# Top-2 mixture-of-experts layer, gated linear attention, and the experts again

A Trainium2 kernel in raw Bass, and a series of changes to it. Each change is traced through the code, then its result is given.

A `Plan` lists the steps once, and each engine runs its own part of every step in that order, with hand-placed semaphores between engines. For each of two expert layers the tokens are normalised and routed to two of eight experts, and Pool scatters their rows into `rows_d`; `slots` turns the expert counts into 71 tiles of 128 rows, and filler rows pad the tails. SP fetches each tile into XG, PE multiplies by the expert's weights, and Pool scatters the results to `y_d` by YIDX, after which `combine` handles each token tile using the weights in W12. The shared expert runs as units of TH, HH and HL buffers, where HL is the low part of a split that either Vector or Pool computes. PSUM banks are handed over by a full and a free semaphore each, and most SBUF work buffers share one tensor, MEM.

## The inputs

The reference program's inputs, by name, type and shape:

~~~text
L0_attn_x: float32 [4, 1024, 256]
L0_attn_Wq: float32 [256, 256]
L0_attn_Wk: float32 [256, 256]
L0_attn_Wv: float32 [256, 256]
L0_attn_Wg: float32 [256, 16]
L0_attn_bg: float32 [16]
L0_attn_Wo: float32 [256, 256]
L0_attn_bo: float32 [256]
L0_ffn_gate_w: float32 [8, 256]
L0_ffn_w_gate: float32 [8, 256, 176]
L0_ffn_w_up: float32 [8, 256, 176]
L0_ffn_w_down: float32 [8, 176, 256]
L0_ffn_shgate_w: float32 [256]
L0_ffn_shw_gate: float32 [256, 352]
L0_ffn_shw_up: float32 [256, 352]
L0_ffn_shw_down: float32 [352, 256]
~~~

## The kernel

This version passes the check below. Parts that the changes do not touch are left out, as marked.

~~~python
import concourse.bass as bass
from concourse import mybir
from collections import namedtuple
from contextlib import ExitStack
import numpy as np
F32 = mybir.dt.float32
F32R = mybir.dt.float32r
U32 = mybir.dt.uint32
I32 = mybir.dt.int32
ALU = mybir.AluOpType
ACT = mybir.ActivationFunctionType
AX = mybir.AxisListType
B, L, D = 4, 1024, 256
HEADS, DH = 16, 16
E, HE, HS = 8, 176, 352
P = 128
KD = D // P
GT = 4
GN = GT * P
NT = B * L // P
NG = NT // GT
CB = L // P
NR = E + 2
VW = DH + 2
QKV = 3 * D + HEADS
LN_EPS, DEN_EPS = 1e-5, 1e-6
BETA_MIN, BETA_MAX = 0.8, 0.9995
SLOTS = 2 * NT + E - 1
ROWS = B * L
ES = ROWS + P
RW = D + 2
PADS = 2 * E - 1
HALF = GN // 2
HJ = (P, P, HS - 2 * P)
REST = HE - P
DUP = 64
ROUND = 12582912.0
C_ID = 0
C_IOTA = C_ID + P
C_HALF = C_IOTA + P
C_FIRST = C_HALF + GT
C_CAUSAL = C_FIRST
C_ONES = C_CAUSAL + P
C_BLOCK = C_ONES + P
C_ROPE = C_BLOCK + 8 * VW
C_PAR = C_ROPE + CB * 16
C_TOK = C_PAR + 2
C_OWN = C_TOK + NT + PADS
C_EXP = C_OWN + GT
C_ROW = C_EXP + 2 * P
C_ALL = C_ROW + E
def constants():
    c = np.zeros((P, C_ALL), np.float32)
    p = np.arange(P)
    c[:, C_ID:C_ID + P] = np.eye(P)
    c[:, C_IOTA:C_IOTA + P] = np.arange(P)
    c[:, C_HALF:C_HALF + GT] = -0.5
    c[:, C_CAUSAL:C_CAUSAL + P] = p[:, None] <= p[None, :]
    c[:, C_ONES:C_ONES + P] = 1.0
    c[:, C_BLOCK:C_BLOCK + 8 * VW] = (p[:, None] // DH) == (np.arange(8 * VW)[None, :] // VW)
    half = DH // 2
    inv = (np.float32(1.0) / np.float32(10000.0) ** (np.arange(half, dtype=np.float32) / np.float32(half))).astype(np.float32)
    ang = (np.arange(L, dtype=np.float32)[:, None] * inv[None, :]).astype(np.float32)
    tab = np.concatenate([np.cos(ang), np.sin(ang)], 1).astype(np.float32)
    c[:, C_ROPE:C_ROPE + CB * 16] = tab.reshape(CB, P, 16).transpose(1, 0, 2).reshape(P, CB * 16)
    c[:, C_PAR] = (p // DH) % 2 == 0
    c[:, C_PAR + 1] = (p // DH) % 2 == 1
    c[:, C_TOK:C_TOK + NT + PADS] = 2 * (np.arange(NT + PADS)[None, :] * P + p[:, None])
    c[:, C_OWN:C_OWN + GT] = (p[:, None] // 32) == np.arange(GT)[None, :]
    c[:, C_ROW:C_ROW + E] = np.arange(E) * ES - 1
    for q in range(P):
        if q % 32 < HEADS:
            h = q % 32
            c[q, C_EXP + h * DH:C_EXP + (h + 1) * DH] = 1.0
    return c
def bc(ap, axis, n):
    v = ap.unsqueeze(axis)
    s = list(v.shape)
    s[axis] = n
    return v.broadcast_to(s)
Use = namedtuple("Use", "bank n full")
Norm = namedtuple("Norm", "kind g f slot before xn used")
RINGS = {"feed": dict(T=(0, 1, 2), GU=(3, 4, 5), PY=(6, 7)),
         "experts": dict(T=(0, 1, 2, 3, 4), G=(5, 6, 7)),
         "attend": dict(T=(5, 6, 7), O=(4,), W=(0,), D=(1,))}
AHEAD = 2
LAG = 3
SLOT_OF = ((0, 1, 2, 0, 1, 2, 0, 1), (0, 2, 1, 3, 4, 0, 2, 1))
A_SLOT = (0, 2)
YGD = 4
def getr(table, key):
    return table.setdefault(key, [])
class Plan:
    def __init__(self):
        self.steps, self.at, self.norms = [], {}, []
        self.uses, self.fulls = [0] * 8, [0] * 8
        self.turn = {}
        self.phase = "feed"
        self.slot_last = {}
        self.units, self.units_by, self.low, self.low_on = 0, {}, [], "dve"
        self.pending, self.unit_key, self.rs, self.xn_turn, self.xn_last = [], [], {}, {}, {}
        self.stage()
    def take(self, key, kind="T"):
        ring = RINGS[self.phase][kind]
        k = self.turn.get((self.phase, kind), 0)
        self.turn[self.phase, kind] = k + 1
        b = ring[k % len(ring)]
        self.at[key] = Use(b, self.uses[b], self.fulls[b])
        self.uses[b] += 1
        self.fulls[b] += kind not in ("PY", "O")
    def add(self, name, *a):
        self.steps.append((name, a))
# ... lines 113 to 120 left out
    def xt(self, r, k):
        self.take(("xt", r, k))
        self.add("xt", r, k)
        self.add("xt_low", r, k)
    def rout(self, r):
        self.take(("rout", r))
        self.add("rout", r)
        self.add("top", r)
    def before(self, f, g):
        r = getr(self.rs, (f, g))
        slot = SLOT_OF[f][g]
        return [lambda: (r.append(self.norm("F", g, f, slot, ("gu", f, g, 1, 2))), self.add("stats", r[0])),
                lambda: self.add("scale", r[0], 0), lambda: self.add("scale", r[0], 1)]
    def route(self, f, g):
        r = getr(self.rs, (f, g))
        return ([lambda: self.xt(r[0], 0), lambda: self.xt(r[0], 1), lambda: self.rout(r[0]), lambda: self.add("weights", r[0]),
                 lambda: (self.take(("rank", r[0])), self.add("rank", r[0])), lambda: self.add("place", r[0])]
                + [lambda c=c: self.add("scatter", r[0], c) for c in range(GT)])
    def shared(self, f, g):
        return [lambda hf=hf, j=j: self.unit(f, g, hf, j) for hf in range(2) for j in range(3)]
# ... lines 141 to 159 left out
    def flush(self):
        if self.pending:
            self.add("hidden", self.pending[-1][4], self.pending[-1][3])
        while self.pending:
            self.down()
    def table(self, f, between):
# ... lines 166 to 168 left out
        self.take(("count", f))
        self.add("count", f)
        self.low_on = "dve"
        for s in between[:1]:
            s()
        self.add("slots", f)
        for s in between[1:]:
            s()
        self.flush()
        self.low_on = "dve"
    def experts(self, f):
        self.phase = "experts"
        self.units_by[f] = self.units
        for j in range(4):
            self.add("fetch", f, j)
        self.xg(f, 0)
        self.xg(f, 1)
        for j in range(SLOTS + 3):
            if j < SLOTS:
                self.take(("g", f, j), "G")
                self.add("expert_up", f, j)
            if 0 <= j - 1 < SLOTS:
                self.take(("ht", f, j - 1))
                self.add("expert_turn", f, j - 1)
            if 0 <= j - 2 < SLOTS:
                self.take(("y", f, j - 2))
                self.add("expert_down", f, j - 2)
            if j + 2 < SLOTS:
                self.xg(f, j + 2)
            if j + 4 < SLOTS:
                self.add("fetch", f, j + 4)
    def xg(self, f, j):
        self.take(("xg", f, j))
        self.add("expert_x", f, j)
    def stage(self):
        self.add("load", 0)
        self.add("load", 1)
        pieces = list(range(NP))
        def prepare():
            if pieces:
                k = pieces.pop(0)
                self.add("split", k)
                if k + 2 < NP:
                    self.add("load", k + 2)
        head = [self.before(0, g) for g in range(3)]
        way = [self.route(0, g) for g in range(2)]
        for s in head[0] + head[1][:1]:
            s()
        prepare()
        for s in way[0][:2] + head[1][1:] + head[2][:1]:
            s()
        prepare()
        for s in way[0][2:] + way[1][:2] + head[2][1:] + way[1][2:5]:
            s()
        for g in range(NG - 2):
            self.feed(0, g, self.shared(0, g), prepare)
        while pieces:
            prepare()
        self.table(0, self.shared(0, NG - 2))
        self.experts(0)
        self.phase = "feed"
        self.attention(self.shared(0, NG - 1))
        self.phase = "feed"
        for g in range(NG - 2):
            self.feed(1, g, self.shared(1, g) if g < 3 else [], lambda: None)
        self.table(1, self.shared(1, 3))
        self.experts(1)
        self.phase = "feed"
        rest = [s for g in range(4, NG) for s in self.shared(1, g)]
        n = len(rest)
        done = 0
        for i in range(YGD - 1):
            self.add("collect", 1, i)
        for i in range(NT):
            if i + YGD - 1 < NT:
                self.add("collect", 1, i + YGD - 1)
            self.add("combine", 1, i)
            while done * NT < (i + 1) * n and done < n:
                rest[done]()
                done += 1
            if i % GT == GT - 1 and i // GT < 4:
                self.add("store", i // GT)
        self.flush()
        for g in range(4, NG):
            self.add("store", g)
    def feed(self, f, g, units, between):
        before = self.before(f, g + 3) if g + 3 < NG else [lambda: None] * 3
        route = self.route(f, g + 2) if g + 2 < NG else [lambda: None] * 10
# ... lines 257 to 264 left out
    def attention(self, fill):
        early, late, end = {}, {}, {}
        def put(where, tick, step):
            where.setdefault(tick, []).append(step)
# ... lines 269 to 312 left out
        put(late, NT + 1, route[1][4])
        fill = list(fill)
        self.low_on = "dve"
        for n in range(-10, NT + 2):
            if n == -2:
                for s in fill:
                    s()
                fill = []
                self.flush()
                self.low_on = "dve"
                self.phase = "attend"
            if fill:
                fill.pop(0)()
            self.chunk(n, early.get(n, []), late.get(n, []), end.get(n, []))
    def beta(self, r, g):
        self.take(("beta", g))
        self.add("beta", r, g)
    def decay(self, g):
        self.take(("decay", g))
        self.add("decay", g)
    def chunk(self, n, early, late, end):
        here, new, old = 0 <= n < NT, 0 <= n + AHEAD < NT, 0 <= n - 1 < NT
        if 0 <= n - 2 < NT:
# ... lines 336 to 385 left out
NP = 2 + E // 2 + E // 2 + KD
def run(plan, parts):
    for name, a in plan.steps:
        if name in parts:
            parts[name](*a)
def build(nc, x_d, wq_d, wk_d, wv_d, wg_d, bg_d, wo_d, bo_d, gw_d, eg_d, eu_d, ed_d, sgw_d, sg_d, su_d, sd_d, c_d, rows_d, y_d, out_d):
# ... lines 392 to 394 left out
    with ctx:
        def sb(name, shape, dt=F32):
            return ctx.enter_context(nc.sbuf_tensor(name, shape, dt))
        def sem(name):
            return ctx.enter_context(nc.semaphore(name))
        X = sb("X", [P, NT, D])
        CN = sb("CN", [P, C_ALL])
        SGU = [sb(f"SGU{k}", [P, 2, KD, HS], F32R) for k in "hl"]
        SD = [sb(f"SD{k}", [P, 3, D], F32R) for k in "hl"]
        EGU = [sb(f"EGU{k}", [P, E, KD, 2 * HE], F32R) for k in "hl"]
        ED = [sb(f"ED{k}", [P, E, D], F32R) for k in "hl"]
        ER = sb("ER", [P, E, D], F32R)
        WP = [sb(f"WP{k}", [P, KD, QKV], F32R) for k in "hl"]
        WO = sb("WO", [P, KD, D])
        R32 = sb("R32", [P, KD, NR])
        WR = sb("WR", [P, KD, 2 * NR], F32R)
        BO = sb("BO", [P, D])
        HBG = sb("HBG", [HEADS, 1])
        ST = sb("ST", [P, GT, 6])
        MV = sb("MV", [P, GT, 2])
        VE = sb("VE", [P, GT])
        NM = sb("NM", [P, GT])
        RS = sb("RS", [P, GT])
        NB = sb("NB", [P, GT])
        LG = sb("LG", [P, GT, NR])
        TOP = sb("TOP", [P, GT, 8])
        IDX = sb("IDX", [P, GT, 8], U32)
        TOPI = sb("TOPI", [P, 2, GT])
        GAP = sb("GAP", [P, GT])
        GTH = sb("GTH", [P, GT])
        SGT = sb("SGT", [P, GT])
        W12 = sb("W12", [P, 2, NT])
        SGC = sb("SGC", [P, NT])
        POSU = sb("POSU", [P, 2, NT], U32)
        POS = sb("POS", [P, 2, GT])
        EJ = sb("EJ", [P, SLOTS + 1])
        YIDX = sb("YIDX", [P, 8], U32)
        EID = sb("EID", [1, SLOTS + 1], I32)
        SRC = sb("SRC", [1, SLOTS + 1], I32)
        NEI = sb("NEI", [1, E], I32)
        SLOTW, ZN = 2 * KD * GN, 10 * KD * GN
        ZH = ZN + 3 * GT * RW
        ZT = ZH + 2 * GT * D
        SIZE = ZT + 1536 + 480
        with nc.sbuf_tensor("MEMR", [P, SIZE], F32R) as MEMR:
            pass
        MEM = sb("MEM", [P, SIZE])
        def zone(a, b):
            top = [a]
            def part(n, dt=F32):
                x = top[0]
                top[0] += n
                assert top[0] <= b, (top, b)
                return MEM[:, x:x + n] if dt == F32 else MEMR[:, x:x + n]
            return part
        part = zone(0, ZN)
        XT = [[part(KD * GN, F32R).rearrange("p (k n) -> p k n", k=KD) for _ in range(2)] for _ in range(5)]
        part = zone(ZN, ZH)
        XN = [part(GT * RW).rearrange("p (c d) -> p c d", c=GT) for _ in range(3)]
        part = zone(ZH, ZT)
        HH = [part(HALF, F32R) for _ in range(3)]
        HL = [part(HALF, F32R) for _ in range(3)]
        TH = [part(HALF) for _ in range(2)]
        part = zone(3 * SLOTW, ZN)
        STG = [part(1408) for _ in range(2)]
        part = zone(ZT, ZT + 1536)
        CMPE = part((SLOTS + 1) * E).rearrange("p (j e) -> p j e", e=E)
        TILES, CUM, LEAP = (part(E) for _ in range(3))
        SRCF = part(SLOTS + 1)[0:1, :]
        FILL = part(RW + PADS - 1)
        part = zone(ZT + 1536, SIZE)
        HOT = part(2 * GT * E).rearrange("p (k t e) -> p k t e", k=2, e=E)
        TMP = part(2 * GT * E).rearrange("p (k t e) -> p k t e", k=2, e=E)
        MX, PB = (part(GT * E).rearrange("p (t e) -> p t e", e=E) for _ in range(2))
        RUN = part((NT + 1) * E).rearrange("p (t e) -> p t e", e=E)
        part = zone(ZN, SIZE)
        XG = [part(RW) for _ in range(4)]
        YS = [part(D) for _ in range(3)]
        TE = [part(HE) for _ in range(2)]
        H = [part(2 * P) for _ in range(2)]
        XGR, HTR = ([[part(D, F32R).rearrange("p (k t) -> p k t", k=2) for _ in range(2)] for _ in range(2)] for _ in range(2))
# ... lines 476 to 478 left out
        RC, RT = part(2 * D), part(2 * D)
        QK = [part(2 * D) for _ in range(2)]
        VA = [part(HEADS * VW).rearrange("p (h d) -> p h d", d=VW) for _ in range(3)]
        YG1 = [part(2 * D) for _ in range(2)]
        part = zone(ZT, ZT + 1536)
        QT, KT = ([part(2 * P).rearrange("p (a t) -> p a t", a=2) for _ in range(2)] for _ in range(2))
        BT, DP = part(P), part(P)
        EN = part(GT)
        IDEC = [part(GT * HEADS).rearrange("p (c h) -> p c h", c=GT) for _ in range(2)]
        PT = [part(2 * GT).rearrange("p (a c) -> p a c", a=2) for _ in range(3)]
        DN, RD = part(HEADS), part(HEADS)
        part = zone(ZH - GT * RW, ZH)
        QM = [part(4 * P).rearrange("p (a o t) -> p a o t", a=2, o=2) for _ in range(2)]
        part = zone(SLOTW, 2 * SLOTW)
        AM = [part(8 * P).rearrange("p (b i t) -> p b i t", b=2, i=4) for _ in range(2)]
        part = zone(ZH, ZT)
        U = [part(16 * VW).rearrange("p (a n) -> p a n", a=2) for _ in range(B)]
        DS = part(16 * VW).rearrange("p (a n) -> p a n", a=2)
        Y = part(D).rearrange("p (h d) -> p h d", d=DH)
        YT = part(D).rearrange("p (k t) -> p k t", k=KD)
        PSA = ctx.enter_context(nc.psum_tensor("PSA", [P, 8 * 512], F32))
        PS = [PSA[:, k * 512:(k + 1) * 512] for k in range(8)]
        SCORES = PSA[:, 0:4 * 512].rearrange("p (b i t) -> p b i t", b=4, i=4)
        ident = CN[:, C_ID:C_ID + P]
        causal = CN[:, C_CAUSAL:C_CAUSAL + P]
        ones = CN[:, C_ONES:C_ONES + P]
        iota = CN[:, C_IOTA:C_IOTA + P]
        tok = CN[:, C_TOK:C_TOK + NT + PADS]
        rope = CN[:, C_ROPE:C_ROPE + CB * 16].rearrange("p (t c) -> p t c", c=16)
        block2 = bc(CN[:, C_BLOCK:C_BLOCK + 8 * VW], 1, 2)
        s_full = [sem(f"bank{k}_full") for k in range(8)]
        s_free = [sem(f"bank{k}_free") for k in range(8)]
        s_const, s_tables, s_small, s_bo, s_wo = (sem(n) for n in ("const_loaded", "tables_loaded", "router_loaded", "bo_loaded", "wo_loaded"))
        s_x = [sem(f"x{g}_loaded") for g in range(NG)]
        s_stage = [sem(f"stage{k}_loaded") for k in range(2)]
        s_whi = sem("weight_high")
        s_wlo = [sem(f"stage{k}_split") for k in range(2)]
# ... lines 516 to 534 left out
        def fresh(eng, key):
            u = at[key]
            if u.n > 0:
                eng.wait_ge(s_free[u.bank], u.n)
            return PS[u.bank]
        def ready(eng, key):
            u = at[key]
            eng.wait_ge(s_full[u.bank], u.full + 1)
            return PS[u.bank]
        def taken(eng, key):
            u = at[key]
            eng.wait_ge(s_free[u.bank], u.n + 1)
        def full(key):
            return s_full[at[key].bank]
        def free(key):
            return s_free[at[key].bank]
        def shaped(ap, like):
            s = like.shape
            if len(s) == 2:
# ... lines 554 to 599 left out
        def high_by(k):
            return sum(splits[:k])
        def low_by(k):
            return sum(splits[k % 2:k + 1:2])
        DVE_PIECES = (0, 1)
        def low_engine(k, i):
            return "dve" if k in DVE_PIECES or pieces[k][1][i][3] is ER else "pool"
        def stored(r, k):
            return 128 * sum(n.kind == "F" and n.xn == k for n in norms[:r])
        first_unit = min(i for i, k in enumerate(units) if k[1] == 1)
        def f_end(f):
            return 1 + max(i for i, n in enumerate(norms) if n.kind == "F" and n.f == f)
        norm_a = {n.g: i for i, n in enumerate(norms) if n.kind == "A"}
        def routed(r):
            return sum(n.kind == "F" for n in norms[:r])
        def lows(engine, m):
            return plan.low[:m].count(engine)
        def low_done(eng, m):
            eng.wait_ge(s_hl if plan.low[m] == "pool" else s_hv, lows(plan.low[m], m) + 1)
        def y_stores(f, k):
            per = len(range(k, SLOTS, 3))
            return 16 * per * (f + 1)
        @block.sync
        def _(sp):
            sp.dma_start(X[:, 0:GT, :], x_view[:, 0]).then_inc(s_x[0], 16)
            sp.dma_start(CN[:, 0:C_FIRST], c_d[:, 0:C_FIRST]).then_inc(s_const, 16)
            def load(k):
                if k >= 2:
                    sp.wait_ge(s_wlo[k % 2], low_by(k - 2))
                stage = STG[k % 2]
                for item in pieces[k][0]:
# ... lines 631 to 634 left out
                    else:
                        rows, a, b, t, src = item
                        dst = stage[0:rows, a:b]
                        if t:
                            dst = dst.rearrange("p (t n) -> p t n", t=t)
                    sp.dma_start(dst, src).then_inc(s_stage[k % 2], 16)
                g = k + 1
                if g < NG:
                    sp.dma_start(X[:, g * GT:(g + 1) * GT, :], x_view[:, g]).then_inc(s_x[g], 16)
                if k == 1:
                    sp.dma_start(CN[:, C_FIRST:C_ALL], c_d[:, C_FIRST:C_ALL]).then_inc(s_tables, 16)
                if k == NP - 1:
                    sp.dma_start(BO[:, :], bo_d.rearrange("(a n) -> a n", a=1).broadcast_to([P, D])).then_inc(s_bo, 16)
                    sp.dma_start(WO[:, :, :], wo_d.rearrange("(k p) n -> p k n", p=P)).then_inc(s_wo, 16)
            def slots(f):
                sp.wait_ge(s_blank, f + 1)
                for w in range(E - 1):
                    sp.dma_start(rows_d[f][E * ES + w * P:E * ES + (w + 1) * P, :], FILL[:, E + w:E + w + RW]).then_inc(s_fill, 16)
                sp.wait_ge(s_ends, f + 1)
                ends = [sp.value_load(NEI[0:1, e:e + 1], min_val=e * ES, max_val=e * ES + ROWS) for e in range(E)]
                for e, end in enumerate(ends):
                    sp.dma_start(rows_d[f][bass.ds(end, P), :], FILL[:, e:e + RW]).then_inc(s_fill, 16)
            def fetch(f, j):
                if j == 0:
                    sp.wait_ge(s_slots, f + 1)
                    sp.wait_ge(s_fill, 16 * PADS * (f + 1))
                    for k in range(3):
                        sp.wait_ge(s_xst[k], stored(f_end(f), k))
                    sp.wait_ge(s_dn, plan.units_by[f])
                    for k in range(KD):
                        taken(sp, ("xt", f_end(f) - 1, k))
                if j >= 4:
                    ready(sp, ("xg", f, j - 4))
                    sp.wait_ge(s_yidx, f * SLOTS + j - 3)
                row = sp.value_load(SRC[0:1, j:j + 1], min_val=0, max_val=E * ES + (E - 2) * P)
                sp.dma_start(XG[j % 4], rows_d[f][bass.ds(row, P), :]).then_inc(s_fetch[j % 4], 16)
            def collect(f, i):
                if i == 0 and f == 1:
                    for k in range(3):
                        sp.wait_ge(s_ys[k], y_stores(1, k))
                if i == 0 and f == 0:
                    for k in range(3):
                        sp.wait_ge(s_ys[k], y_stores(0, k))
                ring = len(s_yg[f])
                if i >= ring:
                    sp.wait_ge(s_cmb, NT * f + i - ring + 1)
                sp.dma_start((YG1, YG2)[f][i % ring], y_view[f][:, i, :]).then_inc(s_yg[f][i % ring], 16)
            def store(g):
                sp.wait_ge(s_out, g + 1)
                sp.dma_start(o_view[:, g], X[:, g * GT:(g + 1) * GT, :]).then_inc(s_store, 16)
            run(plan, {"load": load, "slots": slots, "fetch": fetch, "collect": collect, "store": store})
            sp.wait_ge(s_store, 16 * NG)
        @block.gpsimd
        def _(pool):
            pool.wait_ge(s_prep, 1)
            with nc.allow_non_contiguous_dma("router columns"):
# ... lines 691 to 693 left out
                pool.dma_start(HBG[:, :], bg_d.rearrange("(p a) -> p a", a=1)).then_inc(s_small, 16)
            nc.gpsimd.memset(ER[:, :, :].bitcast(F32), 0.0).then_inc(s_clear, 1)
            pool.wait_ge(s_const, 16)
            def split(k):
                stage = STG[k % 2]
                for i, (rows, a, b, W, which) in enumerate(pieces[k][1]):
# ... lines 700 to 702 left out
                    pool.wait_ge(s_whi, high_by(k) + i + 2)
                    nc.gpsimd.tensor_tensor(lo, stage[0:rows, a:b], hi.bitcast(F32), ALU.subtract).then_inc(s_wlo[k % 2], 1)
            def stats(r):
                pool.wait_ge(s_var, r + 1)
                if r > 0:
                    pool.wait_ge(s_xn, r)
                nc.gpsimd.tensor_tensor(RS[:, :], VE[:, :], CN[:, C_HALF:C_HALF + GT], ALU.pow).then_inc(s_pow, 1)
                pool.wait_ge(s_pow, r + 1)
                nc.gpsimd.tensor_tensor(NB[:, :], NM[:, :], RS[:, :], ALU.mult).then_inc(s_rstd, 1)
            def bias(i):
                if i == 0:
                    pool.wait_ge(s_bo, 16)
                if i % GT == 0:
                    pool.wait_ge(s_xn, norm_a[i // GT] + 1)
                nc.gpsimd.tensor_tensor(X[:, i, :], X[:, i, :], BO[:, :], ALU.add).then_inc(s_boa, 1)
            def place(r):
                n = norms[r]
                pool.wait_ge(s_xn, r + 1)
                pool.wait_ge(s_pos, routed(r) + 1)
            def scatter(r, c):
                n = norms[r]
                i = n.g * GT + c
                for k in range(2):
                    pool.indirect_dma_start(out=rows_d[n.f], out_offset=bass.IndirectOffsetOnAxis(ap=POSU[:, k, i:i + 1], axis=0),
                                            in_=XN[n.xn][:, c, :], in_offset=None).then_inc(s_xst[n.xn], 16)
            def blank(f):
                nc.gpsimd.memset(FILL, 0.0).then_inc(s_zero, 1)
                pool.wait_ge(s_zero, f + 1)
                nc.gpsimd.tensor_copy(FILL[:, D + 1:D + 1 + PADS], tok[:, NT:NT + PADS]).then_inc(s_blank, 1)
            def hidden(m, j):
                h = HJ[j]
                if plan.low[m] != "pool":
                    return
                pool.wait_ge(s_hh, m + 1)
                if m >= 3:
                    pool.wait_ge(s_dn, m - 2)
                nc.gpsimd.tensor_tensor(HL[m % 3][0:h, :], TH[m % 2][0:h, :], HH[m % 3][0:h, :].bitcast(F32), ALU.subtract).then_inc(s_hl, 1)
            def expert_x(f, j):
                if j == 0:
                    pool.wait_ge(s_dn, plan.units_by[f])
                    for k in range(3):
                        pool.wait_ge(s_xst[k], stored(f_end(f), k))
                    for k in range(2):
                        h = nc.gpsimd.memset(H[k][:, :], 0.0)
                    h.then_inc(s_pads, 1)
                    pool.wait_ge(s_slots, f + 1)
                pool.wait_ge(s_fetch[j % 4], 16 * (f * len(range(j % 4, SLOTS, 4)) + j // 4 + 1))
                x = XG[j % 4]
                nc.gpsimd.tensor_scalar(YIDX[:, j % 8:j % 8 + 1], x[:, D:D + 1], EJ[:, j:j + 1], x[:, D + 1:D + 2], ALU.is_equal, ALU.add).then_inc(s_yidx, 1)
            def expert_down(f, j):
                taken(pool, ("y", f, j))
                pool.wait_ge(s_yidx, f * SLOTS + j + 1)
                pool.indirect_dma_start(out=y_d[f], out_offset=bass.IndirectOffsetOnAxis(ap=YIDX[:, j % 8:j % 8 + 1], axis=0),
                                        in_=YS[j % 3], in_offset=None).then_inc(s_ys[j % 3], 16)
            def attend_start():
                for k in range(3):
                    pool.wait_ge(s_ys[k], y_stores(0, k))
                for k in range(3):
                    nc.gpsimd.memset(VA[k][:, :, :], 1.0)
                nc.gpsimd.memset(BT[:, :], 0.0).then_inc(s_start, 1)
            def proj(n):
                taken(pool, ("qk", n))
                nc.gpsimd.tensor_tensor(RC, RC, RT, ALU.add).then_inc(s_ro, 1)
            def scale_v(n):
                va = VA[n % 3]
# ... lines 768 to 771 left out
                nc.gpsimd.tensor_tensor(va[:, :, 0:DH], va[:, :, 0:DH], bc(idec, 2, DH), ALU.mult)
                nc.gpsimd.tensor_copy(va[:, :, DH], idec).then_inc(s_va, 1)
            def state(n):
                taken(pool, ("ds", n))
                u = U[n % B]
                if n < B:
                    nc.gpsimd.tensor_tensor(u, DS, block2, ALU.mult).then_inc(s_u, 1)
                else:
                    g = n // B - 1
                    pool.wait_ge(s_av, 2 * n + 1)
                    nc.gpsimd.tensor_tensor(u, u, bc(PT[g % 3][:, :, n % B], 2, 8 * VW), ALU.mult)
                    nc.gpsimd.tensor_tensor(DS, DS, block2, ALU.mult).then_inc(s_dsm, 1)
                    pool.wait_ge(s_dsm, n - B + 1)
                    nc.gpsimd.tensor_tensor(u, u, DS, ALU.add).then_inc(s_u, 1)
            run(plan, {"split": split, "stats": stats, "bias": bias, "place": place, "scatter": scatter, "blank": blank, "hidden": hidden, "expert_x": expert_x, "expert_down": expert_down, "attend_start": attend_start,
                       "proj": proj, "scale_v": scale_v, "state": state})
        @block.scalar
        def _(act):
# ... lines 790 to 823 left out
            def gate_up(f, g, slot, hf, j, m):
                h = HJ[j]
                t = ready(act, ("gu", f, g, hf, j))
                if f == 1 and m == first_unit:
                    ready(act, ("wo", NT - 1))
                if m >= 2:
                    low_done(act, m - 2)
                a(TH[m % 2][0:h, :], t[0:h, 0:HALF], ACT.Silu).then_inc(s_th, 1)
            def hidden(m, j):
                h = HJ[j]
                taken(act, units[m])
                if m >= 3:
                    act.wait_ge(s_dn, m - 2)
                a(HH[m % 3][0:h, :], TH[m % 2][0:h, :], ACT.Copy).then_inc(s_hh, 1)
            def expert_x(f, j):
                t = ready(act, ("xg", f, j))
                if j >= 2:
                    ready(act, ("g", f, j - 2))
                a(XGR[j % 2][0][:, :, :], t[:, 0:D].rearrange("p (k t) -> p k t", k=KD), ACT.Copy).then_inc(s_xgh, 1)
            def expert_up(f, j):
                t = ready(act, ("g", f, j))
                if j >= 2:
                    taken(act, ("g", f, j - 2))
                a(TE[j % 2], t[:, 0:HE], ACT.Silu).then_inc(s_te, 1)
# ... lines 848 to 894 left out
            def state(n):
                t = ready(act, ("ds", n))
                if n > 0:
                    act.wait_ge(s_u, n)
                a(DS, t[:, 0:16 * VW].rearrange("p (a n) -> p a n", a=2), ACT.Copy).then_inc(free(("ds", n)), 1)
            def wo_turn(n):
                t = ready(act, ("wo_turn", n))
# ... lines 902 to 908 left out
        def _(dve):
# ... lines 910 to 915 left out
            def settle():
                dve.drain()
# ... lines 918 to 925 left out
            def stats(r):
# ... lines 927 to 939 left out
                v.tensor_scalar(VE[:, :], MV[:, :, 1], LN_EPS, None, ALU.add)
                v.tensor_scalar(NM[:, :], MV[:, :, 0], -1.0, None, ALU.mult).then_inc(s_var, 1)
            def tile_stats(g, c):
                settle()
# ... lines 944 to 948 left out
                dve.wait_ge(s_xh, r * KD + k + 1)
                t = PS[at["xt", r, k].bank]
                v.tensor_tensor(XT[n.slot][1][:, k, :], t[:, :], XT[n.slot][0][:, k, :].bitcast(F32), ALU.subtract).then_inc(free(("xt", r, k)), 1)
            def top(r):
                n = norms[r]
                tiles = slice(n.g * GT, (n.g + 1) * GT)
                t = ready(dve, ("rout", r))[:, 0:GT * 2 * NR].rearrange("p (c a e) -> p c a e", c=GT, a=2)
                if r == 0:
                    dve.wait_ge(s_const, 16)
                    dve.wait_ge(s_tables, 16)
                v.tensor_copy(LG[:, :, :], t[:, :, 1, :])
                settle()
                v.tensor_tensor(LG[:, :, :], t[:, :, 0, :], LG[:, :, :], ALU.add).then_inc(free(("rout", r)), 1)
                settle()
                for c in range(GT):
                    v.max(TOP[:, c, :], LG[:, c, 0:E])
                settle()
                v.tensor_tensor(GAP[:, :], TOP[:, :, 1], TOP[:, :, 0], ALU.subtract).then_inc(s_gap, 1)
                for c in range(GT):
# ... lines 968 to 979 left out
                for c in range(GT):
                    i = n.g * GT + c
                    last = v.tensor_tensor(RUN[:, i + 1, :], RUN[:, i, :], MX[:, c, :], ALU.add)
                    settle()
                last.then_inc(s_hot, 1)
            def weights(r):
                n = norms[r]
                tiles = slice(n.g * GT, (n.g + 1) * GT)
                dve.wait_ge(s_e2, n.f * NG + n.g + 1)
                v.tensor_scalar(W12[:, 0, tiles], GTH[:, :], -0.25, 0.25, ALU.mult, ALU.add)
                v.tensor_scalar(W12[:, 1, tiles], GTH[:, :], 0.25, 0.25, ALU.mult, ALU.add)
                v.tensor_scalar(SGC[:, tiles], SGT[:, :], 0.25, 0.25, ALU.mult, ALU.add)
            def gate_up(f, g, slot, hf, j, m):
                h = HJ[j]
                t = PS[at["gu", f, g, hf, j].bank]
                dve.wait_ge(s_th, m + 1)
                v.tensor_tensor(TH[m % 2][0:h, :], t[0:h, HALF:2 * HALF], TH[m % 2][0:h, :], ALU.mult).then_inc(free(("gu", f, g, hf, j)), 1)
            def hidden(m, j):
                if plan.low[m] != "dve":
                    return
                h = HJ[j]
                dve.wait_ge(s_hh, m + 1)
                if m >= 3:
                    dve.wait_ge(s_dn, m - 2)
                v.tensor_tensor(HL[m % 3][0:h, :], TH[m % 2][0:h, :], HH[m % 3][0:h, :].bitcast(F32), ALU.subtract).then_inc(s_hv, 1)
# ... lines 1005 to 1012 left out
            def place(r):
                n = norms[r]
                tiles = slice(n.g * GT, (n.g + 1) * GT)
                t = ready(dve, ("rank", r))
                v.tensor_tensor(PB, t[:, 0:GT * E].rearrange("p (t e) -> p t e", e=E), bc(CN[:, C_ROW:C_ROW + E], 1, GT), ALU.add).then_inc(free(("rank", r)), 1)
                settle()
                v.tensor_tensor(TMP, HOT, bc(PB, 1, 2), ALU.mult)
                settle()
                v.tensor_reduce(POS[:, :, :], TMP, AX.X, ALU.add)
                settle()
                v.tensor_copy(POSU[:, :, tiles], POS[:, :, :]).then_inc(s_pos, 1)
            def slots(f):
                t = ready(dve, ("count", f))
                v.scalar_tensor_tensor(NEI[:, :], t[0:1, 0:E], 1.0, CN[0:1, C_ROW:C_ROW + E], ALU.add, ALU.add).then_inc(s_ends, 1)
                v.tensor_scalar(TILES, t[:, 0:E], 63.5, 1.0 / P, ALU.add, ALU.mult).then_inc(free(("count", f)), 1)
                settle()
                v.tensor_scalar(TILES, TILES, ROUND, -ROUND, ALU.add, ALU.add)
                settle()
                v.tensor_tensor_scan(CUM, TILES, TILES, 0.0, ALU.add, ALU.max)
                v.tensor_scalar(LEAP, TILES, -float(P), float(ES), ALU.mult, ALU.add)
                settle()
                v.tensor_tensor(CMPE, bc(iota[:, 0:SLOTS + 1], 2, E), bc(CUM, 1, SLOTS + 1), ALU.is_ge)
                settle()
                v.tensor_reduce(EJ[:, :], CMPE, AX.X, ALU.add)
                settle()
                v.tensor_scalar(EJ[:, :], EJ[:, :], float(E - 1), None, ALU.min)
                v.tensor_tensor(CMPE[0:1], CMPE[0:1], bc(LEAP[0:1], 1, SLOTS + 1), ALU.mult)
                settle()
                v.tensor_copy(EID[:, :], EJ[0:1, :]).then_inc(s_eid, 1)
                v.tensor_reduce(SRCF, CMPE[0:1], AX.X, ALU.add)
                settle()
                v.scalar_tensor_tensor(SRC[:, :], iota[0:1, 0:SLOTS + 1], float(P), SRCF, ALU.mult, ALU.add).then_inc(s_slots, 1)
            def expert_x(f, j):
                dve.wait_ge(s_xgh, f * SLOTS + j + 1)
                t = PS[at["xg", f, j].bank]
                v.tensor_tensor(XGR[j % 2][1][:, :, :], t[:, 0:D].rearrange("p (k t) -> p k t", k=KD), XGR[j % 2][0][:, :, :].bitcast(F32),
                                ALU.subtract).then_inc(free(("xg", f, j)), 1)
            def expert_up(f, j):
                t = PS[at["g", f, j].bank]
                dve.wait_ge(s_te, f * SLOTS + j + 1)
                if j == 0:
                    dve.wait_ge(s_pads, f + 1)
# ... lines 1055 to 1058 left out
                v.tensor_tensor(h[:, P:2 * P].rearrange("p (a n) -> p a n", a=2)[:, :, 0:REST], bc(t[:, HE + P:2 * HE], 1, 2),
                                bc(TE[j % 2][:, P:HE], 1, 2), ALU.mult).then_inc(free(("g", f, j)), 1)
            def expert_turn(f, j):
                dve.wait_ge(s_hth, f * SLOTS + j + 1)
                t = PS[at["ht", f, j].bank]
                v.tensor_tensor(HTR[j % 2][1][:, :, :], t[:, 0:D].rearrange("p (k t) -> p k t", k=2), HTR[j % 2][0][:, :, :].bitcast(F32),
# ... lines 1065 to 1073 left out
            def store(g):
                settle()
                v.sem_inc(s_out, 1)
            def beta_decay(g):
# ... lines 1078 to 1083 left out
                settle()
                v.tensor_scalar(EN, CN[:, C_OWN:C_OWN + GT], DP[:, P - 1:P], None, ALU.mult).then_inc(s_dp, 1)
            def decay(g):
                t = ready(dve, ("decay", g))
# ... lines 1088 to 1094 left out
            def proj(n):
                t = ready(dve, ("qk", n))[:, :].rearrange("p (h a d) -> p h a d", a=2, d=8)
                if n == 0:
                    dve.wait_ge(s_tables, 16)
                tb = rope[:, n // B, :]
                rc = RC.rearrange("p (h a d) -> p h a d", a=2, d=8)
# ... lines 1101 to 1105 left out
                v.scalar_tensor_tensor(rt[:, :, 0, :], t[:, :, 1, :], -1.0, sin, ALU.mult, ALU.mult)
                v.tensor_tensor(rt[:, :, 1, :], t[:, :, 0, :], sin, ALU.mult).then_inc(free(("qk", n)), 1)
            def phi(n):
                dve.wait_ge(s_ex, n + 1)
# ... lines 1110 to 1112 left out
            def mask(n, h):
                dve.wait_ge(s_sc, 4 * n + 4)
                if n >= 1:
                    dve.wait_ge(s_av, 2 * n + h - 1)
                v.tensor_tensor(AM[h], SCORES[:, 2 * h:2 * h + 2], bc(bc(causal, 1, 4), 1, 2), ALU.mult).then_inc(s_mask, 1)
            def attend(n):
                g, c = n // GT, n % GT
# ... lines 1120 to 1124 left out
                settle()
                v.tensor_tensor(Y, o[:, :, 0:DH], bc(RD, 2, DH), ALU.mult).then_inc(free(("o", n)), 1)
            def wo_add(n):
                t = ready(dve, ("wo", n))
                dve.wait_ge(s_boa, n + 1)
                v.tensor_tensor(X[:, n, :], t[:, 0:D], X[:, n, :], ALU.add).then_inc(free(("wo", n)), 1)
# ... lines 1131 to 1135 left out
        def _(pe):
            mm = nc.tensor.matmul
            PASSES = ((0, 0), (0, 1), (1, 0))
            def split_done(k):
                pe.wait_ge(s_wlo[k % 2], low_by(k))
# ... lines 1141 to 1162 left out
            def gate_up(f, g, slot, hf, j, m):
                h = HJ[j]
                key = ("gu", f, g, hf, j)
                t = fresh(pe, key)
                if f == 0 and g == 0 and hf == 0 and j == 0:
                    split_done(0)
                for w in range(2):
                    i = 0
                    for k in range(KD):
                        for a, b in PASSES:
                            last = mm(t[0:h, w * HALF:(w + 1) * HALF], SGU[b][:, w, k, j * P:j * P + h],
                                      XT[slot][a][:, k, hf * HALF:(hf + 1) * HALF], start=i == 0, stop=i == 3 * KD - 1, skip_group_check=True)
                            i += 1
                last.then_inc(full(key), 1)
# ... lines 1177 to 1198 left out
            def count(f):
                t = fresh(pe, ("count", f))
                mm(t[:, 0:E], ones, RUN[:, NT, :], start=True, stop=True).then_inc(full(("count", f)), 1)
            def expert_x(f, j):
                t = fresh(pe, ("xg", f, j))
                pe.wait_ge(s_fetch[j % 4], 16 * (f * len(range(j % 4, SLOTS, 4)) + j // 4 + 1))
                for k in range(KD):
                    last = nc.tensor.transpose(t[:, k * P:(k + 1) * P], XG[j % 4][:, k * P:(k + 1) * P], ident)
                last.then_inc(full(("xg", f, j)), 1)
# ... lines 1208 to 1229 left out
            def expert_down(f, j):
# ... lines 1231 to 1237 left out
                mm(o, ht[0][0:DUP + REST, 1, :], ER[0:DUP + REST, bass.ds(e, 1), :], start=False, stop=False)
                mm(o, ht[1][0:DUP + REST, 1, :], ER[0:DUP + REST, bass.ds(e, 1), :], start=False, stop=True).then_inc(full(("y", f, j)), 1)
            def beta(r, g):
                t = fresh(pe, ("beta", g))
# ... lines 1242 to 1289 left out
            def state(n):
                t = fresh(pe, ("ds", n))
                for a in range(2):
                    last = mm(t[:, a * 8 * VW:(a + 1) * 8 * VW], QK[n % 2][:, D + a * P:D + (a + 1) * P], VA[n % 3][:, 8 * a:8 * a + 8, :],
                              start=True, stop=True, skip_group_check=True)
                last.then_inc(full(("ds", n)), 1)
            def values(n, h):
                if h == 0:
# ... lines 1298 to 1332 left out
_INS = ["L0_attn_x", "L0_attn_Wq", "L0_attn_Wk", "L0_attn_Wv", "L0_attn_Wg", "L0_attn_bg", "L0_attn_Wo", "L0_attn_bo",
        "L0_ffn_gate_w", "L0_ffn_w_gate", "L0_ffn_w_up", "L0_ffn_w_down", "L0_ffn_shgate_w", "L0_ffn_shw_gate",
        "L0_ffn_shw_up", "L0_ffn_shw_down"]
def kernel(**inputs):
    import concourse.bacc as _bacc
    from concourse.bass_utils import run_bass_kernel_spmd as _run
    nc = _bacc.Bacc("TRN2", target_bir_lowering=False, num_devices=1)
    arrays, args = {}, []
    for name in _INS:
        a = np.ascontiguousarray(inputs[name])
        arrays[f"in_{name}"] = a
        args.append(nc.dram_tensor(f"in_{name}", a.shape, mybir.dt.from_np(a.dtype), kind="ExternalInput").ap())
    c = constants()
    arrays["in_constants"] = c
    args.append(nc.dram_tensor("in_constants", c.shape, F32, kind="ExternalInput").ap())
    args.append([nc.dram_tensor(f"expert_rows{f}", (E * ES + (E - 1) * P, RW), F32).ap() for f in range(2)])
    args.append([nc.dram_tensor(f"expert_out{f}", (2 * ROWS + 2 * P * PADS, D), F32).ap() for f in range(2)])
    args.append(nc.dram_tensor("out", (B, L, D), F32, kind="ExternalOutput").ap())
    build(nc, *args)
    r = _run(nc, [arrays], core_ids=[0])
    return r.results[0]["out"]
~~~

## The check

Each version is built for the chip and then run in the instruction-level simulator with its race detector on. The run must end, and the outputs must be finite and agree with the reference within bounds. A version can fail by a data race (a PSUM bank conflict among them), a semaphore race, a deadlock, NaN or inf, wrong values, a read of memory that it has not written, or a refusal by the build. The simulator fills memory that was never written with NaN and refuses most reads of bytes that still belong to an earlier tile.

## Change 1, to the kernel above

~~~diff
--- before.py
+++ after.py
@@ -97,7 +97,7 @@
         self.turn = {}
         self.phase = "feed"
         self.slot_last = {}
-        self.units, self.units_by, self.low, self.low_on = 0, {}, [], "dve"
+        self.units, self.units_by, self.low, self.low_on = 0, {}, [], "pool"
         self.pending, self.unit_key, self.rs, self.xn_turn, self.xn_last = [], [], {}, {}, {}
         self.stage()
     def take(self, key, kind="T"):
@@ -175,7 +175,7 @@
         for s in between[1:]:
             s()
         self.flush()
-        self.low_on = "dve"
+        self.low_on = "pool"
     def experts(self, f):
         self.phase = "experts"
         self.units_by[f] = self.units
@@ -319,7 +319,7 @@
                     s()
                 fill = []
                 self.flush()
-                self.low_on = "dve"
+                self.low_on = "pool"
                 self.phase = "attend"
             if fill:
                 fill.pop(0)()
@@ -986,8 +986,8 @@
                 n = norms[r]
                 tiles = slice(n.g * GT, (n.g + 1) * GT)
                 dve.wait_ge(s_e2, n.f * NG + n.g + 1)
-                v.tensor_scalar(W12[:, 0, tiles], GTH[:, :], -0.25, 0.25, ALU.mult, ALU.add)
-                v.tensor_scalar(W12[:, 1, tiles], GTH[:, :], 0.25, 0.25, ALU.mult, ALU.add)
+                v.tensor_scalar(W12[:, 0, tiles], GTH[:, :], 0.25, 0.25, ALU.mult, ALU.add)
+                v.tensor_scalar(W12[:, 1, tiles], GTH[:, :], -0.25, 0.25, ALU.mult, ALU.add)
                 v.tensor_scalar(SGC[:, tiles], SGT[:, :], 0.25, 0.25, ALU.mult, ALU.add)
             def gate_up(f, g, slot, hf, j, m):
                 h = HJ[j]
~~~

The change moves the HL subtraction of the units issued under the three edited low_on settings from the Vector engine to Pool, and exchanges the signs with which weights forms the two rows of W12 from GTH. Two things are to be checked: whether each W12 row weights the y_d row of its own expert, and whether Pool's HL writes are ordered with every use of TH, HH and HL.

In the kernel above `weights` forms W12 row 0 as 0.25 − 0.25·GTH and row 1 as 0.25 + 0.25·GTH; the diff forms them the other way round. GAP is still `TOP[:, :, 1]` minus `TOP[:, :, 0]`. A slot's y_d row is still YIDX, which is `x[:, D + 1:D + 2]` plus one where column D equals EJ. Each expert's output therefore stays in its row and meets the other expert's weight: for GTH = −0.5, 0.375 and 0.125 change places. The rows still add up to 0.5, so all stays finite, but every token with a nonzero GTH gets the wrong mixture, in both layers.

Pool's `hidden` waits for `s_hh` at m + 1, so ACT has copied the multiplied TH into HH. It waits for `s_dn` at m − 2 before it rewrites `HL[m % 3]`. ACT overwrites `TH[m % 2]` only after `low_done(act, m - 2)`, which selects `s_hl` for a Pool unit. The subtraction is ordered; the weights are exchanged.

Verdict: it gives wrong values.

Result: the version gave wrong values.

~~~text
output 0 (4, 1024, 256): relative error 7.978e-01 (under 2e-2 is asked for); farthest at (3, 955, 59): -15.078836441040039 for 3.491961717605591
~~~

## Change 2, to the kernel above

~~~diff
--- before.py
+++ after.py
@@ -175,7 +175,7 @@
         for s in between[1:]:
             s()
         self.flush()
-        self.low_on = "dve"
+        self.low_on = "pool"
     def experts(self, f):
         self.phase = "experts"
         self.units_by[f] = self.units
~~~

The change sets low_on to "pool" at the end of table, so that units issued afterwards, until low_on is next set, have their HL subtraction on Pool. Two things are to be checked: whether Pool's HL writes follow the last use of the MEM bytes that HL shares with expert buffers, and whether waits on s_hl and s_hv count each unit on the engine that signals it.

HL occupies MEM columns 14104 to 14871, and HTR, carved from ZN, occupies 13928 to 14951. The last reads of HTR are PE's matmuls of slot 70, SLOTS being 71, and the final one signals `full(("y", f, j))`. Pool's `expert_down` for that slot opens with `taken(pool, ("y", f, j))`, the release of that bank use. `experts` issues no unit, and `attention` sets "dve" before it pops its fill, so the new setting reaches the 24 units of `rest`. Their `hidden` steps stand behind slot 70 on Pool's in-order queue. Matmuls complete in program order, so every HTR read precedes Pool's first HL write.

By the unit counts 36 + 6 + 6 + 18 + 6, those units are 72 to 95. Vector's `hidden` returns unless `plan.low[m]` is "dve" and raises `s_hv`; Pool's returns unless it is "pool" and raises `s_hl`. `low_done` chooses by the same entry and waits for that engine's earlier units plus one. At m = 74 ACT thus awaits Pool's unit 72 before rewriting TH[0].

Verdict: it passes the check.

Result: the version passed the check.

## Change 3, on top of change 2

~~~diff
--- before.py
+++ after.py
@@ -29,7 +29,6 @@
 ROWS = B * L
 ES = ROWS + P
 RW = D + 2
-PADS = 2 * E - 1
 HALF = GN // 2
 HJ = (P, P, HS - 2 * P)
 REST = HE - P
@@ -45,7 +44,7 @@
 C_ROPE = C_BLOCK + 8 * VW
 C_PAR = C_ROPE + CB * 16
 C_TOK = C_PAR + 2
-C_OWN = C_TOK + NT + PADS
+C_OWN = C_TOK + NT + 1
 C_EXP = C_OWN + GT
 C_ROW = C_EXP + 2 * P
 C_ALL = C_ROW + E
@@ -65,7 +64,7 @@
     c[:, C_ROPE:C_ROPE + CB * 16] = tab.reshape(CB, P, 16).transpose(1, 0, 2).reshape(P, CB * 16)
     c[:, C_PAR] = (p // DH) % 2 == 0
     c[:, C_PAR + 1] = (p // DH) % 2 == 1
-    c[:, C_TOK:C_TOK + NT + PADS] = 2 * (np.arange(NT + PADS)[None, :] * P + p[:, None])
+    c[:, C_TOK:C_TOK + NT + 1] = 2 * (np.arange(NT + 1)[None, :] * P + p[:, None])
     c[:, C_OWN:C_OWN + GT] = (p[:, None] // 32) == np.arange(GT)[None, :]
     c[:, C_ROW:C_ROW + E] = np.arange(E) * ES - 1
     for q in range(P):
@@ -97,7 +96,7 @@
         self.turn = {}
         self.phase = "feed"
         self.slot_last = {}
-        self.units, self.units_by, self.low, self.low_on = 0, {}, [], "dve"
+        self.units, self.units_by, self.low, self.low_on = 0, {}, [], "pool"
         self.pending, self.unit_key, self.rs, self.xn_turn, self.xn_last = [], [], {}, {}, {}
         self.stage()
     def take(self, key, kind="T"):
@@ -319,7 +318,7 @@
                     s()
                 fill = []
                 self.flush()
-                self.low_on = "dve"
+                self.low_on = "pool"
                 self.phase = "attend"
             if fill:
                 fill.pop(0)()
@@ -461,7 +460,7 @@
         CMPE = part((SLOTS + 1) * E).rearrange("p (j e) -> p j e", e=E)
         TILES, CUM, LEAP = (part(E) for _ in range(3))
         SRCF = part(SLOTS + 1)[0:1, :]
-        FILL = part(RW + PADS - 1)
+        FILL = part(RW)
         part = zone(ZT + 1536, SIZE)
         HOT = part(2 * GT * E).rearrange("p (k t e) -> p k t e", k=2, e=E)
         TMP = part(2 * GT * E).rearrange("p (k t e) -> p k t e", k=2, e=E)
@@ -503,7 +502,7 @@
         causal = CN[:, C_CAUSAL:C_CAUSAL + P]
         ones = CN[:, C_ONES:C_ONES + P]
         iota = CN[:, C_IOTA:C_IOTA + P]
-        tok = CN[:, C_TOK:C_TOK + NT + PADS]
+        tok = CN[:, C_TOK:C_TOK + NT + 1]
         rope = CN[:, C_ROPE:C_ROPE + CB * 16].rearrange("p (t c) -> p t c", c=16)
         block2 = bc(CN[:, C_BLOCK:C_BLOCK + 8 * VW], 1, 2)
         s_full = [sem(f"bank{k}_full") for k in range(8)]
@@ -648,16 +647,15 @@
                     sp.dma_start(WO[:, :, :], wo_d.rearrange("(k p) n -> p k n", p=P)).then_inc(s_wo, 16)
             def slots(f):
                 sp.wait_ge(s_blank, f + 1)
-                for w in range(E - 1):
-                    sp.dma_start(rows_d[f][E * ES + w * P:E * ES + (w + 1) * P, :], FILL[:, E + w:E + w + RW]).then_inc(s_fill, 16)
+                sp.dma_start(rows_d[f][E * ES:E * ES + P, :], FILL).then_inc(s_fill, 16)
                 sp.wait_ge(s_ends, f + 1)
                 ends = [sp.value_load(NEI[0:1, e:e + 1], min_val=e * ES, max_val=e * ES + ROWS) for e in range(E)]
-                for e, end in enumerate(ends):
-                    sp.dma_start(rows_d[f][bass.ds(end, P), :], FILL[:, e:e + RW]).then_inc(s_fill, 16)
+                for end in ends:
+                    sp.dma_start(rows_d[f][bass.ds(end, P), :], FILL).then_inc(s_fill, 16)
             def fetch(f, j):
                 if j == 0:
                     sp.wait_ge(s_slots, f + 1)
-                    sp.wait_ge(s_fill, 16 * PADS * (f + 1))
+                    sp.wait_ge(s_fill, 16 * (E + 1) * (f + 1))
                     for k in range(3):
                         sp.wait_ge(s_xst[k], stored(f_end(f), k))
                     sp.wait_ge(s_dn, plan.units_by[f])
@@ -666,7 +664,7 @@
                 if j >= 4:
                     ready(sp, ("xg", f, j - 4))
                     sp.wait_ge(s_yidx, f * SLOTS + j - 3)
-                row = sp.value_load(SRC[0:1, j:j + 1], min_val=0, max_val=E * ES + (E - 2) * P)
+                row = sp.value_load(SRC[0:1, j:j + 1], min_val=0, max_val=E * ES)
                 sp.dma_start(XG[j % 4], rows_d[f][bass.ds(row, P), :]).then_inc(s_fetch[j % 4], 16)
             def collect(f, i):
                 if i == 0 and f == 1:
@@ -728,7 +726,7 @@
             def blank(f):
                 nc.gpsimd.memset(FILL, 0.0).then_inc(s_zero, 1)
                 pool.wait_ge(s_zero, f + 1)
-                nc.gpsimd.tensor_copy(FILL[:, D + 1:D + 1 + PADS], tok[:, NT:NT + PADS]).then_inc(s_blank, 1)
+                nc.gpsimd.tensor_copy(FILL[:, D + 1:D + 2], tok[:, NT:NT + 1]).then_inc(s_blank, 1)
             def hidden(m, j):
                 h = HJ[j]
                 if plan.low[m] != "pool":
@@ -986,8 +984,8 @@
                 n = norms[r]
                 tiles = slice(n.g * GT, (n.g + 1) * GT)
                 dve.wait_ge(s_e2, n.f * NG + n.g + 1)
-                v.tensor_scalar(W12[:, 0, tiles], GTH[:, :], -0.25, 0.25, ALU.mult, ALU.add)
-                v.tensor_scalar(W12[:, 1, tiles], GTH[:, :], 0.25, 0.25, ALU.mult, ALU.add)
+                v.tensor_scalar(W12[:, 0, tiles], GTH[:, :], 0.25, 0.25, ALU.mult, ALU.add)
+                v.tensor_scalar(W12[:, 1, tiles], GTH[:, :], -0.25, 0.25, ALU.mult, ALU.add)
                 v.tensor_scalar(SGC[:, tiles], SGT[:, :], 0.25, 0.25, ALU.mult, ALU.add)
             def gate_up(f, g, slot, hf, j, m):
                 h = HJ[j]
@@ -1041,7 +1039,9 @@
                 v.tensor_copy(EID[:, :], EJ[0:1, :]).then_inc(s_eid, 1)
                 v.tensor_reduce(SRCF, CMPE[0:1], AX.X, ALU.add)
                 settle()
-                v.scalar_tensor_tensor(SRC[:, :], iota[0:1, 0:SLOTS + 1], float(P), SRCF, ALU.mult, ALU.add).then_inc(s_slots, 1)
+                v.scalar_tensor_tensor(SRCF, iota[0:1, 0:SLOTS + 1], float(P), SRCF, ALU.mult, ALU.add)
+                settle()
+                v.tensor_scalar(SRC[:, :], SRCF, float(E * ES), None, ALU.min).then_inc(s_slots, 1)
             def expert_x(f, j):
                 dve.wait_ge(s_xgh, f * SLOTS + j + 1)
                 t = PS[at["xg", f, j].bank]
@@ -1345,8 +1345,8 @@
     c = constants()
     arrays["in_constants"] = c
     args.append(nc.dram_tensor("in_constants", c.shape, F32, kind="ExternalInput").ap())
-    args.append([nc.dram_tensor(f"expert_rows{f}", (E * ES + (E - 1) * P, RW), F32).ap() for f in range(2)])
-    args.append([nc.dram_tensor(f"expert_out{f}", (2 * ROWS + 2 * P * PADS, D), F32).ap() for f in range(2)])
+    args.append([nc.dram_tensor(f"expert_rows{f}", (E * ES + P, RW), F32).ap() for f in range(2)])
+    args.append([nc.dram_tensor(f"expert_out{f}", (2 * ROWS + 2 * P, D), F32).ap() for f in range(2)])
     args.append(nc.dram_tensor("out", (B, L, D), F32, kind="ExternalOutput").ap())
     build(nc, *args)
     r = _run(nc, [arrays], core_ids=[0])
~~~

The change replaces the PADS distinct filler tiles with one FILL tile, clamps SRC at E * ES, shrinks the DRAM tensors, moves more HL subtractions to Pool, and exchanges the signs in W12. Two things are to be checked: whether expert_down's scatters may share one set of padding rows in y_d without a race, and whether each W12 row weights the y_d row of its own expert.

FILL is now one tile whose column D + 1 is `tok[:, NT:NT + 1]`, or 8192 + 2p. All filler rows carry it, so YIDX sends row p of any filler copy to y_d row 8192 + 2p, plus one only where EJ is 0. With T = `CUM[7]` tiles in use, SRC is clamped to 33792 for slots T to 70, which are filler on all 128 partitions; slot T − 1, the last expert's tail, is filler above its count. T reaches 71 only with 896 tail fillers. Pool's `expert_down` waits for the PSUM release and `s_yidx`, then issues the scatter; slots j − 1 and j signal different `s_ys`. Per the Trainium skill (DMA: Bandwidth & Descriptors), only a waited completion semaphore orders DMAs across engines. Consecutive scatters write the same y_d rows unordered. Token rows end at 8191, so a chip would lose only padding; the detector's rule is what breaks.

`weights` also exchanges the W12 signs while GAP and YIDX are untouched, so each expert gets the other's weight. Only the finished output shows that, after the scatters.

Verdict: it fails with a data race.

Result: the version failed with a data race.

~~~text
RaceCondition: Single-core race (core 0)
WRITE(expert_out0) without proper synchronization with prior op WRITE(expert_out0) that updates y2_stored to 352, but this WRITE only waited on y2_stored >= 336. Both are SDMA packets (numbered per (queue, engine) ring, over the whole run, in the order their producers registered them): prior is packet #134 on SWDGE queue 0 (qPoolDynamic) engine 12; current is packet #135 on SWDGE queue 0 (qPoolDynamic) engine 0: different SDMA engines of one queue, and nothing but a waited semaphore orders packets across engines. Remedy: wait the earlier DMA's semaphore before issuing the later one, or keep ev [cut]
[cut]
~~~

## Change 4, on top of change 2

~~~diff
--- before.py
+++ after.py
@@ -97,7 +97,7 @@
         self.turn = {}
         self.phase = "feed"
         self.slot_last = {}
-        self.units, self.units_by, self.low, self.low_on = 0, {}, [], "dve"
+        self.units, self.units_by, self.low, self.low_on = 0, {}, [], "pool"
         self.pending, self.unit_key, self.rs, self.xn_turn, self.xn_last = [], [], {}, {}, {}
         self.stage()
     def take(self, key, kind="T"):
@@ -319,7 +319,7 @@
                     s()
                 fill = []
                 self.flush()
-                self.low_on = "dve"
+                self.low_on = "pool"
                 self.phase = "attend"
             if fill:
                 fill.pop(0)()
@@ -657,7 +657,7 @@
             def fetch(f, j):
                 if j == 0:
                     sp.wait_ge(s_slots, f + 1)
-                    sp.wait_ge(s_fill, 16 * PADS * (f + 1))
+                    sp.wait_ge(s_fill, 16 * (E + 1) * (f + 1))
                     for k in range(3):
                         sp.wait_ge(s_xst[k], stored(f_end(f), k))
                     sp.wait_ge(s_dn, plan.units_by[f])
@@ -666,7 +666,7 @@
                 if j >= 4:
                     ready(sp, ("xg", f, j - 4))
                     sp.wait_ge(s_yidx, f * SLOTS + j - 3)
-                row = sp.value_load(SRC[0:1, j:j + 1], min_val=0, max_val=E * ES + (E - 2) * P)
+                row = sp.value_load(SRC[0:1, j:j + 1], min_val=0, max_val=E * ES)
                 sp.dma_start(XG[j % 4], rows_d[f][bass.ds(row, P), :]).then_inc(s_fetch[j % 4], 16)
             def collect(f, i):
                 if i == 0 and f == 1:
~~~

The change moves further HL subtractions to Pool, lowers the s_fill count awaited in fetch to 16 * (E + 1) per layer, and lowers the max_val of the SRC load to E * ES. Two things are to be checked: whether every value that slots writes to SRC lies within the declared bound, and whether the s_fill count ensures that all filler rows have landed in rows_d before fetch reads them.

For a slot j past T = `CUM[7]`, `slots` adds all eight LEAP values to 128·j, which gives SRC = E * ES + 128·(j − T). T is at least 64 and j at most 70, so SRC can reach 33792 + 768 = 34560, while the load now declares 33792. The bound is false from slot T + 1 on, when that slot exists. Such a load has j of at least 65, so SP meets the wait at `j == 0` before it.

SP's `slots` issues seven filler DMAs and eight DMAs at the experts' ends, each raising `s_fill` by 16, 240 in all for layer 0. `fetch` now waits for 16 · 9 = 144. The Trainium skill (DMA: Bandwidth & Descriptors) states that completion is not FIFO per issuing engine and that each DMA's increments arrive engine by engine. Any nine of the fifteen, or parts of all of them, can therefore make 144. Six tiles may be outstanding when SP starts reading `rows_d`. The value does not identify which fillers have landed, so the semaphore wait is a race, and a real one on the chip.

Verdict: it fails with a semaphore race.

Result: the version failed with a semaphore race.

~~~text
SemaphoreRace: SP (I-238) waits for semaphore $147 fillers_stored >= 144, which can be met by SP (I-113) (incremented it to 16), SP (I-114) (incremented it to 32), SP (I-115) (incremented it to 48), SP (I-116) (incremented it to 64), SP (I-117) (incremented it to 80), SP (I-118) (incremented it to 96), SP (I-119) (incremented it to 112), SP (I-197) (incremented it to 128), SP (I-202) (incremented it to 144) and also by SP (I-119) (incremented it to 112), SP (I-197) (incremented it to 128), SP (I-202) (incremented it to 144), SP (I-207) (incremented it to 160), SP (I-212) (incremented it to 176), SP (I-217) (incremented it to 192), SP (I-222) (incremented it to 208), SP (I-227) (incremented it to 224), SP (I-232) (incremented it to 240): on hardware the wait may pass after either.
~~~

## Change 5, on top of change 2

~~~diff
--- before.py
+++ after.py
@@ -65,7 +65,7 @@
     c[:, C_ROPE:C_ROPE + CB * 16] = tab.reshape(CB, P, 16).transpose(1, 0, 2).reshape(P, CB * 16)
     c[:, C_PAR] = (p // DH) % 2 == 0
     c[:, C_PAR + 1] = (p // DH) % 2 == 1
-    c[:, C_TOK:C_TOK + NT + PADS] = 2 * (np.arange(NT + PADS)[None, :] * P + p[:, None])
+    c[:, C_TOK:C_TOK + NT + 1] = 2 * (np.arange(NT + 1)[None, :] * P + p[:, None])
     c[:, C_OWN:C_OWN + GT] = (p[:, None] // 32) == np.arange(GT)[None, :]
     c[:, C_ROW:C_ROW + E] = np.arange(E) * ES - 1
     for q in range(P):
@@ -97,7 +97,7 @@
         self.turn = {}
         self.phase = "feed"
         self.slot_last = {}
-        self.units, self.units_by, self.low, self.low_on = 0, {}, [], "dve"
+        self.units, self.units_by, self.low, self.low_on = 0, {}, [], "pool"
         self.pending, self.unit_key, self.rs, self.xn_turn, self.xn_last = [], [], {}, {}, {}
         self.stage()
     def take(self, key, kind="T"):
@@ -319,7 +319,7 @@
                     s()
                 fill = []
                 self.flush()
-                self.low_on = "dve"
+                self.low_on = "pool"
                 self.phase = "attend"
             if fill:
                 fill.pop(0)()
@@ -461,7 +461,7 @@
         CMPE = part((SLOTS + 1) * E).rearrange("p (j e) -> p j e", e=E)
         TILES, CUM, LEAP = (part(E) for _ in range(3))
         SRCF = part(SLOTS + 1)[0:1, :]
-        FILL = part(RW + PADS - 1)
+        FILL = part(RW)
         part = zone(ZT + 1536, SIZE)
         HOT = part(2 * GT * E).rearrange("p (k t e) -> p k t e", k=2, e=E)
         TMP = part(2 * GT * E).rearrange("p (k t e) -> p k t e", k=2, e=E)
@@ -503,7 +503,7 @@
         causal = CN[:, C_CAUSAL:C_CAUSAL + P]
         ones = CN[:, C_ONES:C_ONES + P]
         iota = CN[:, C_IOTA:C_IOTA + P]
-        tok = CN[:, C_TOK:C_TOK + NT + PADS]
+        tok = CN[:, C_TOK:C_TOK + NT + 1]
         rope = CN[:, C_ROPE:C_ROPE + CB * 16].rearrange("p (t c) -> p t c", c=16)
         block2 = bc(CN[:, C_BLOCK:C_BLOCK + 8 * VW], 1, 2)
         s_full = [sem(f"bank{k}_full") for k in range(8)]
@@ -648,16 +648,15 @@
                     sp.dma_start(WO[:, :, :], wo_d.rearrange("(k p) n -> p k n", p=P)).then_inc(s_wo, 16)
             def slots(f):
                 sp.wait_ge(s_blank, f + 1)
-                for w in range(E - 1):
-                    sp.dma_start(rows_d[f][E * ES + w * P:E * ES + (w + 1) * P, :], FILL[:, E + w:E + w + RW]).then_inc(s_fill, 16)
+                sp.dma_start(rows_d[f][E * ES:E * ES + P, :], FILL).then_inc(s_fill, 16)
                 sp.wait_ge(s_ends, f + 1)
                 ends = [sp.value_load(NEI[0:1, e:e + 1], min_val=e * ES, max_val=e * ES + ROWS) for e in range(E)]
-                for e, end in enumerate(ends):
-                    sp.dma_start(rows_d[f][bass.ds(end, P), :], FILL[:, e:e + RW]).then_inc(s_fill, 16)
+                for end in ends:
+                    sp.dma_start(rows_d[f][bass.ds(end, P), :], FILL).then_inc(s_fill, 16)
             def fetch(f, j):
                 if j == 0:
                     sp.wait_ge(s_slots, f + 1)
-                    sp.wait_ge(s_fill, 16 * PADS * (f + 1))
+                    sp.wait_ge(s_fill, 16 * (E + 1) * (f + 1))
                     for k in range(3):
                         sp.wait_ge(s_xst[k], stored(f_end(f), k))
                     sp.wait_ge(s_dn, plan.units_by[f])
@@ -666,7 +665,7 @@
                 if j >= 4:
                     ready(sp, ("xg", f, j - 4))
                     sp.wait_ge(s_yidx, f * SLOTS + j - 3)
-                row = sp.value_load(SRC[0:1, j:j + 1], min_val=0, max_val=E * ES + (E - 2) * P)
+                row = sp.value_load(SRC[0:1, j:j + 1], min_val=0, max_val=E * ES)
                 sp.dma_start(XG[j % 4], rows_d[f][bass.ds(row, P), :]).then_inc(s_fetch[j % 4], 16)
             def collect(f, i):
                 if i == 0 and f == 1:
@@ -728,7 +727,7 @@
             def blank(f):
                 nc.gpsimd.memset(FILL, 0.0).then_inc(s_zero, 1)
                 pool.wait_ge(s_zero, f + 1)
-                nc.gpsimd.tensor_copy(FILL[:, D + 1:D + 1 + PADS], tok[:, NT:NT + PADS]).then_inc(s_blank, 1)
+                nc.gpsimd.tensor_copy(FILL[:, D + 1:D + 2], tok[:, NT:NT + 1]).then_inc(s_blank, 1)
             def hidden(m, j):
                 h = HJ[j]
                 if plan.low[m] != "pool":
@@ -955,7 +954,6 @@
                 t = ready(dve, ("rout", r))[:, 0:GT * 2 * NR].rearrange("p (c a e) -> p c a e", c=GT, a=2)
                 if r == 0:
                     dve.wait_ge(s_const, 16)
-                    dve.wait_ge(s_tables, 16)
                 v.tensor_copy(LG[:, :, :], t[:, :, 1, :])
                 settle()
                 v.tensor_tensor(LG[:, :, :], t[:, :, 0, :], LG[:, :, :], ALU.add).then_inc(free(("rout", r)), 1)
@@ -986,8 +984,8 @@
                 n = norms[r]
                 tiles = slice(n.g * GT, (n.g + 1) * GT)
                 dve.wait_ge(s_e2, n.f * NG + n.g + 1)
-                v.tensor_scalar(W12[:, 0, tiles], GTH[:, :], -0.25, 0.25, ALU.mult, ALU.add)
-                v.tensor_scalar(W12[:, 1, tiles], GTH[:, :], 0.25, 0.25, ALU.mult, ALU.add)
+                v.tensor_scalar(W12[:, 0, tiles], GTH[:, :], 0.25, 0.25, ALU.mult, ALU.add)
+                v.tensor_scalar(W12[:, 1, tiles], GTH[:, :], -0.25, 0.25, ALU.mult, ALU.add)
                 v.tensor_scalar(SGC[:, tiles], SGT[:, :], 0.25, 0.25, ALU.mult, ALU.add)
             def gate_up(f, g, slot, hf, j, m):
                 h = HJ[j]
@@ -1041,7 +1039,9 @@
                 v.tensor_copy(EID[:, :], EJ[0:1, :]).then_inc(s_eid, 1)
                 v.tensor_reduce(SRCF, CMPE[0:1], AX.X, ALU.add)
                 settle()
-                v.scalar_tensor_tensor(SRC[:, :], iota[0:1, 0:SLOTS + 1], float(P), SRCF, ALU.mult, ALU.add).then_inc(s_slots, 1)
+                v.scalar_tensor_tensor(SRCF, iota[0:1, 0:SLOTS + 1], float(P), SRCF, ALU.mult, ALU.add)
+                settle()
+                v.tensor_scalar(SRC[:, :], SRCF, float(E * ES), None, ALU.min).then_inc(s_slots, 1)
             def expert_x(f, j):
                 dve.wait_ge(s_xgh, f * SLOTS + j + 1)
                 t = PS[at["xg", f, j].bank]
@@ -1345,8 +1345,8 @@
     c = constants()
     arrays["in_constants"] = c
     args.append(nc.dram_tensor("in_constants", c.shape, F32, kind="ExternalInput").ap())
-    args.append([nc.dram_tensor(f"expert_rows{f}", (E * ES + (E - 1) * P, RW), F32).ap() for f in range(2)])
-    args.append([nc.dram_tensor(f"expert_out{f}", (2 * ROWS + 2 * P * PADS, D), F32).ap() for f in range(2)])
+    args.append([nc.dram_tensor(f"expert_rows{f}", (E * ES + P, RW), F32).ap() for f in range(2)])
+    args.append([nc.dram_tensor(f"expert_out{f}", (2 * ROWS + 2 * P, D), F32).ap() for f in range(2)])
     args.append(nc.dram_tensor("out", (B, L, D), F32, kind="ExternalOutput").ap())
     build(nc, *args)
     r = _run(nc, [arrays], core_ids=[0])
~~~

The change uses one filler tile instead of PADS, clamps SRC at E * ES, moves more HL subtractions to Pool, removes the s_tables wait from top, and exchanges the signs in W12. Two things are to be checked: whether every Vector read of the CN tables still follows their load, and whether each W12 row weights the y_d row of its own expert.

SP brings CN in two DMAs: `CN[:, 0:C_FIRST]`, 260 columns, raises `s_const`, and `CN[:, C_FIRST:C_ALL]`, issued in `load(1)`, raises `s_tables`. C_TOK is 790 and C_ROW 1097, so the token numbers and row bases of routing come with the second. In the version it starts from, Vector's `top(0)` waits for both, ahead of `place(0)` and its `CN[:, C_ROW:C_ROW + E]`. Now Vector enters the routing of group 0 on `s_const`; its printed wait for `s_tables` is in `proj(0)`, after `experts(0)`. `s_const` is raised by the first DMA alone, so it says nothing of the second DMA. Vector's table read in `top(0)` races with the load of CN.

`weights` also exchanges the W12 rows while GAP and YIDX stay, so each y_d row gets the other expert's weight. All fillers now name y_d row 8192 + 2p, and Pool's `expert_down` issues consecutive scatters to it without awaiting the earlier `s_ys`. Both faults show only after group 0's routing, so the CN race is met first.

Verdict: it fails with a data race.

Result: the version failed with a data race.

~~~text
RaceCondition: Single-core race (core 0)
READ(CN) without proper synchronization with prior op WRITE(CN) that updates tables_loaded to 16, but this READ only waited on tables_loaded >= 0. The prior op is SDMA packets on HWDGE queue of SP (qSPDynamicHW) engines 0,1,2,3,4,5,6,7,8,9,10,11,12,13,14,15 (#10 on engine 0).
Prior Instruction I-62 :  SP DMACopy out=[dt.float32@CN_set+260:[[1105, 128], [1, 845]]] in=[dt.float32@in_constants_set+260:[[1105, 128], [1, 845]]] queue=qSPDynamicHW mode=Copy oob_is_err=True cce_op=AluOpType.bypass single_packet=False ant_dge_precooked=True  update:S[tables_loaded]+=16
Current Instruction I-8404 : DVE TensorCopy out=[dt.float32@MEM_set+10497:[[17400, 128], [258, 4]]] in=[dt.float32@CN_set+790:[[1105, 128], [1, 4]]] 
~~~
